# Rebalancing of the attention-weight transpose between the TensorE path and the VectorE-plus-DMA path, with new piece edges, a two-half layout of the moved squares, a single residual-input buffer and reordered slots

A Trainium2 kernel in raw Bass, reviewed for correctness before it was run.

## The reference

~~~python
import numpy as np
import jax
import jax.numpy as jnp
def _softmax(x, axis=-1):
    return jax.nn.softmax(x, axis=axis)
def _gelu(x):
    return jax.nn.gelu(x, approximate=True)
def _silu(x):
    return jax.nn.silu(x)
def _sigmoid(x):
    return jax.nn.sigmoid(x)
def _layernorm(x, axis=-1, eps=1e-05):
    m = jnp.mean(x, axis=axis, keepdims=True)
    v = jnp.var(x, axis=axis, keepdims=True)
    return (x - m) / jnp.sqrt(v + eps)
def _scatter_add(tgt, idx, src, axis=0):
    return tgt.at[idx].add(src)
def _segment_sum(src, seg, n):
    return jax.ops.segment_sum(src, seg, n)
kernel_name = 'mk_adj_resnorm_d1_adj_r2_15dd5a'
def setup_inputs(seed: int=0):
    np.random.seed(seed)
    _w = jnp.asarray
    def _rec_inputs():
        import jax
        import jax.numpy as jnp
        _gk = jax.random.key(seed)
        x = -1.394e-06 + 0.9999 * jax.random.normal(jax.random.fold_in(_gk, 1), (4096, 256), jnp.float32)
        _a = jax.random.bernoulli(jax.random.fold_in(_gk, 2), 0.00390625, (4096, 4096))
        _a = jnp.logical_or(_a, jnp.swapaxes(_a, -1, -2))
        _a = jnp.logical_or(_a, jnp.eye(4096, dtype=bool))
        adj = _a
        return (x, adj)
    x, adj = _rec_inputs()
    def _L0_gnn_setup():
        import jax, jax.numpy as jnp
        import numpy as np
        import math
        N = 4096
        D_IN = 256
        LOCAL_D = 256
        GLOBAL_D = 256
        key = jax.random.key(seed)
        ks = jax.random.split(key, 16)
        s = 1.0 / math.sqrt(D_IN)
        adj = jax.random.bernoulli(ks[0], 0.01, (N, N))
        adj = adj | jnp.eye(N, dtype=bool)
        return {'adj_matrix': adj, 'x': jax.random.normal(ks[1], (N, D_IN), jnp.float32), 'masked_x': jax.random.normal(ks[2], (N, D_IN), jnp.float32), 'Wlq': jax.random.normal(ks[3], (D_IN, LOCAL_D), jnp.float32) * s, 'Wlk': jax.random.normal(ks[4], (D_IN, LOCAL_D), jnp.float32) * s, 'Wlv': jax.random.normal(ks[5], (D_IN, D_IN), jnp.float32) * s, 'blv': jax.random.normal(ks[6], (D_IN,), jnp.float32) * 0.01, 'Wgq': jax.random.normal(ks[7], (D_IN, GLOBAL_D), jnp.float32) * s, 'Wgk': jax.random.normal(ks[8], (D_IN, GLOBAL_D), jnp.float32) * s, 'Wgv': jax.random.normal(ks[9], (D_IN, D_IN), jnp.float32) * s, 'bgv': jax.random.normal(ks[10], (D_IN,), jnp.float32) * 0.01, 'Wes': jax.random.normal(ks[11], (D_IN, 1), jnp.float32) * s, 'Wev': jax.random.normal(ks[12], (D_IN, D_IN), jnp.float32) * s, 'bev': jax.random.normal(ks[13], (D_IN,), jnp.float32) * 0.01}
    _L0_gnn_all = _L0_gnn_setup()
    _L0_gnn_in = {k: v for k, v in _L0_gnn_all.items() if k in ('masked_x', 'Wlq', 'Wlk', 'Wlv', 'blv', 'Wgq', 'Wgk', 'Wgv', 'bgv', 'Wes', 'Wev', 'bev')}
    del _L0_gnn_all
    return {'x': x, 'adj': adj, 'L0_gnn_masked_x': _L0_gnn_in['masked_x'], 'L0_gnn_Wlq': _L0_gnn_in['Wlq'], 'L0_gnn_Wlk': _L0_gnn_in['Wlk'], 'L0_gnn_Wlv': _L0_gnn_in['Wlv'], 'L0_gnn_blv': _L0_gnn_in['blv'], 'L0_gnn_Wgq': _L0_gnn_in['Wgq'], 'L0_gnn_Wgk': _L0_gnn_in['Wgk'], 'L0_gnn_Wgv': _L0_gnn_in['Wgv'], 'L0_gnn_bgv': _L0_gnn_in['bgv'], 'L0_gnn_Wes': _L0_gnn_in['Wes'], 'L0_gnn_Wev': _L0_gnn_in['Wev'], 'L0_gnn_bev': _L0_gnn_in['bev']}
def reference(x, adj, L0_gnn_masked_x, L0_gnn_Wlq, L0_gnn_Wlk, L0_gnn_Wlv, L0_gnn_blv, L0_gnn_Wgq, L0_gnn_Wgk, L0_gnn_Wgv, L0_gnn_bgv, L0_gnn_Wes, L0_gnn_Wev, L0_gnn_bev):
    import jax
    import jax.numpy as jnp
    def _L0_gnn_ref(adj_matrix, x, masked_x, Wlq, Wlk, Wlv, blv, Wgq, Wgk, Wgv, bgv, Wes, Wev, bev):
        import jax, jax.numpy as jnp
        import numpy as np
        import math
        N = 4096
        D_IN = 256
        LOCAL_D = 256
        GLOBAL_D = 256
        scale = 1.0 / math.sqrt(D_IN)
        x_bar = jnp.mean(x, axis=0, keepdims=True)
        lQ = masked_x @ Wlq
        lK = x @ Wlk
        lV = x @ Wlv + blv
        gQ = masked_x @ Wgq
        gK = x_bar @ Wgk
        gV = x_bar @ Wgv + bgv
        es = masked_x @ Wes
        eV = masked_x @ Wev + bev
        local_scores = lQ @ lK.T * scale
        local_scores = jnp.where(adj_matrix, local_scores, jnp.float32(-1000000000.0))
        global_scores = gQ @ gK.T * scale
        max_score = jnp.maximum(jnp.max(local_scores, axis=1, keepdims=True), jnp.maximum(global_scores, es))
        le = jnp.exp(local_scores - max_score)
        ge = jnp.exp(global_scores - max_score)
        ee = jnp.exp(es - max_score)
        denom = jnp.sum(le, axis=-1, keepdims=True) + ge + ee
        res = le / denom @ lV + ge / denom * gV + ee / denom * eV
        x_recon = jnp.maximum(res, masked_x)
        return x_recon
    x = _layernorm(x + _L0_gnn_ref(adj, x, L0_gnn_masked_x, L0_gnn_Wlq, L0_gnn_Wlk, L0_gnn_Wlv, L0_gnn_blv, L0_gnn_Wgq, L0_gnn_Wgk, L0_gnn_Wgv, L0_gnn_bgv, L0_gnn_Wes, L0_gnn_Wev, L0_gnn_bev), axis=-1)
    return x
_drawn_inputs = setup_inputs
def setup_inputs(seed=0):
    import zlib
    import numpy as np
    out = dict(_drawn_inputs(seed))
    spreads = {}
    factors = {'L0_gnn_blv': 8.0,
     'L0_gnn_Wgq': 64.0,
     'L0_gnn_Wgk': 64.0,
     'L0_gnn_Wgv': 64.0,
     'L0_gnn_bgv': 64.0,
     'L0_gnn_Wes': 2.816,
     'L0_gnn_bev': 41.158}
    for name, (base, spread) in spreads.items():
        noise = np.random.default_rng([zlib.crc32(name.encode()), seed]).standard_normal(out[name].shape)
        drawn = base * np.exp(spread * noise) if base else spread * noise
        out[name] = jnp.asarray(drawn.astype(out[name].dtype))
    for name, factor in factors.items():
        out[name] = (out[name] * factor).astype(out[name].dtype)
    return out
~~~

## The kernel before

This version passed the check below.

~~~python
from contextlib import ExitStack
import concourse.bass as bass
from concourse import mybir
from concourse.alu_op_type import AluOpType as ALU
F32 = mybir.dt.float32
F32R = mybir.dt.float32r
U8 = mybir.dt.uint8
ACT = mybir.ActivationFunctionType
AX_X = mybir.AxisListType.X
P = 128
N = 4096
D = 256
C = D // P
TILES = N // P
PAIRS = TILES // 2
KEYS = 512
BLOCKS = N // KEYS
SUB = KEYS // P
EDGES = (0, 1, 3, 5, 8)
PIECES = len(EDGES) - 1
B = 32
QUADS = P // B
MOVED = 5
STAYED = BLOCKS - MOVED
MOVED_KEYS = MOVED * KEYS
MOVED_PIECES = PIECES - EDGES.index(STAYED)
PIECE_ORDER = ((2, 3), (0,), (1,))
MOVES = 16 * QUADS * (QUADS - 1)
SCALE = D ** -0.5
MASKED = 1.0e9
LOWEST = -3.0e38
EPS = 1.0e-5
S_BANK, T_BANK, O_BANK, M_BANK, E_BANK = 0, 2, 4, 6, 7
def back(i, par, n):
    return i - (n + 1 - par) // 2, (par - n) % 2
def exists(i):
    return not isinstance(i, int) or 0 <= i < PAIRS
def at_least(engine, semaphore, value):
    if not isinstance(value, int) or value > 0:
        engine.wait_ge(semaphore, value)
def piece_keys(piece):
    return slice(EDGES[piece] * KEYS, EDGES[piece + 1] * KEYS)
def is_last(i, par):
    return isinstance(i, int) and (i, par) == (PAIRS - 1, 1)
def stayed(i, par):
    return BLOCKS if is_last(i, par) else STAYED
def pieces_in_slot(i, par, j):
    if is_last(i, par):
        return (j,) if j < PIECES else ()
    return PIECE_ORDER[j] if j < len(PIECE_ORDER) else ()
def exps_before(i, par, piece):
    order = [p for j in range(BLOCKS) for p in pieces_in_slot(i, par, j)]
    return order.index(piece) + 1
def keep_apart(engine):
    engine.nop(nofuse=True)
def gnn_resnorm(nc, x, adj, masked_x, wlq, wlk, wlv, blv, wgq, wgk, wgv, bgv, wes, wev, bev, out):
    with ExitStack() as ctx:
        def sb(name, shape, dt, where=ctx):
            return where.enter_context(nc.sbuf_tensor(name, shape, dt))
        def sem(name):
            return ctx.enter_context(nc.semaphore(name))
        kt_hi = sb("kt_hi", [P, C, N], F32R)
        kt_lo = sb("kt_lo", [P, C, N], F32R)
        val = sb("val", [P, N // P, 2 * D], F32R)
        ident = sb("ident", [P, P], F32)
        we_hi = sb("we_hi", [P, C, D + 2], F32R)
        we_lo = sb("we_lo", [P, C, D + 2], F32R)
        bev_all = sb("bev_all", [P, D + 2], F32)
        gv = sb("gv", [P, D], F32)
        minus_half = sb("minus_half", [P, 1], F32)
        adj_in = [sb("adj_in0", [P, N], U8)]
        m_in = sb("m_in", [P, 2, D], F32)
        mt_hi = [sb(f"mt_hi{k}", [P, C, P], F32R) for k in range(2)]
        mt_lo = [sb(f"mt_lo{k}", [P, C, P], F32R) for k in range(2)]
        prep = ExitStack()
        x_in = [sb(f"x_in{k}", [P, SUB, D], F32, prep) for k in range(2)]
        xs_hi = [sb(f"xs_hi{k}", [P, C, KEYS], F32R, prep) for k in range(2)]
        xs_lo = [sb(f"xs_lo{k}", [P, C, KEYS], F32R, prep) for k in range(2)]
        raw = {k: sb(f"raw_{k}", [P, C, D], F32, prep) for k in ("wlq", "wlk", "wlv")}
        wk_t = sb("wk_t", [P, C, D], F32, prep)
        a_hi = sb("a_hi", [P, C, D], F32R, prep)
        a_lo = sb("a_lo", [P, C, D], F32R, prep)
        wv_hi = sb("wv_hi", [P, C, D], F32R, prep)
        wv_lo = sb("wv_lo", [P, C, D], F32R, prep)
        blv_all = sb("blv_all", [P, D], F32, prep)
        v_sum = sb("v_sum", [P, SUB, D], F32, prep)
        wq_t = sb("wq_t", [P, C, D], F32, prep)
        raw.update({k: sb(f"raw_{k}", [P, C, D], F32, prep) for k in ("wgq", "wgk", "wgv")})
        raw["we"] = sb("raw_we", [P, C, D + 2], F32, prep)
        bgv_all = sb("bgv_all", [P, D], F32, prep)
        xsum = sb("xsum", [P, C, BLOCKS], F32, prep)
        xtot = sb("xtot", [P, C], F32, prep)
        xmean = sb("xmean", [P, C, P], F32, prep)
        gk = sb("gk", [P, C], F32, prep)
        prep.close()
        score = [sb(f"score{k}", [P, N], F32) for k in range(2)]
        ev = [sb(f"ev{k}", [P, D + 2 + BLOCKS], F32) for k in range(2)]
        neg_max = [sb(f"neg_max{k}", [P, 1], F32) for k in range(2)]
        parts = [sb(f"parts{k}", [P, PIECES + 2], F32) for k in range(2)]
        adj_in.append(sb("adj_in1", [P, N], U8))
        den = sb("den", [P, 1], F32)
        rden = sb("rden", [P, 1], F32)
        stats = sb("stats", [P, 6], F32)
        mean_var = sb("mean_var", [P, 2], F32)
        var_eps = sb("var_eps", [P, 1], F32)
        rstd = sb("rstd", [P, 1], F32)
        acc = sb("acc", [P, D], F32)
        y = sb("y", [P, D], F32)
        pt_hi = [sb(f"pt_hi{k}", [P, KEYS], F32R) for k in range(2)]
        pt_lo = [sb(f"pt_lo{k}", [P, KEYS], F32R) for k in range(2)]
        turned = sb("turned", [P, QUADS, MOVED_KEYS // P, B], F32)
        fin_in = [sb(f"fin_in{k}", [P, 2, D], F32) for k in range(2)]
        ps = ctx.enter_context(nc.psum_tensor("ps", [P, 8, KEYS], F32))
        consts_ready = sem("consts_ready")
        wlq_loaded = sem("wlq_loaded")
        wlk_loaded = sem("wlk_loaded")
        wv_loaded = sem("wv_loaded")
        wg_loaded = sem("wg_loaded")
        x_loaded = [sem(f"x_loaded{k}") for k in range(2)]
        prep_pe = sem("prep_pe")
        prep_dve = sem("prep_dve")
        xt_ready = sem("xt_ready")
        xs_hi_ready = sem("xs_hi_ready")
        xs_ready = sem("xs_ready")
        v_ready = sem("v_ready")
        v_summed = sem("v_summed")
        v_hi_ready = sem("v_hi_ready")
        v_split = sem("v_split")
        k_ready = sem("k_ready")
        k_hi_ready = sem("k_hi_ready")
        k_split = sem("k_split")
        adj_loaded = [sem(f"adj_loaded{k}") for k in range(2)]
        m_loaded = sem("m_loaded")
        fin_loaded = [sem(f"fin_loaded{k}") for k in range(2)]
        out_stored = sem("out_stored")
        bias_ready = sem("bias_ready")
        s_ready = sem("s_ready")
        s_masked = sem("s_masked")
        max_ready = sem("max_ready")
        exp_ready = sem("exp_ready")
        ge_ready = sem("ge_ready")
        turned_ready = sem("turned_ready")
        moved = [sem(f"moved{k}") for k in range(2)]
        kept = sem("kept")
        t_ready = sem("t_ready")
        pt_hi_ready = sem("pt_hi_ready")
        pt_ready = sem("pt_ready")
        pv_done = sem("pv_done")
        mt_ready = sem("mt_ready")
        mt_hi_ready = sem("mt_hi_ready")
        mt_split = sem("mt_split")
        e_ready = sem("e_ready")
        e_copied = sem("e_copied")
        den_ready = sem("den_ready")
        rden_ready = sem("rden_ready")
        gv_added = sem("gv_added")
        o_used = sem("o_used")
        ev_used = sem("ev_used")
        res_ready = sem("res_ready")
        fin_used = sem("fin_used")
        stats_ready = sem("stats_ready")
        mean_ready = sem("mean_ready")
        y_ready = sem("y_ready")
        var_ready = sem("var_ready")
        rstd_ready = sem("rstd_ready")
        block = ctx.enter_context(nc.Block())
        x_blocks = x.rearrange("(b a p) d -> b p a d", a=SUB, p=P)
        m_pairs = masked_x.rearrange("(i a p) d -> i p a d", a=2, p=P)
        m_tiles = masked_x.rearrange("(t p) d -> t p d", p=P)
        x_tiles = x.rearrange("(t p) d -> t p d", p=P)
        adj_tiles = adj.rearrange("(t p) n -> t p n", p=P)
        out_tiles = out.rearrange("(t p) d -> t p d", p=P)
        def rows_by_chunk(w):
            return w.rearrange("(r p) n -> p r n", p=P)
        def one_row(b):
            return b.rearrange("(a n) -> a n", a=1)
        def squares(par):
            return score[par][:, N - MOVED_KEYS:].rearrange("p (a k q) -> p a k q", a=QUADS, q=B)
        def transposed(par, g, stays):
            if stays:
                return by_squares(ps[:, T_BANK + g % 2, :])
            return squares(par)[:, :, (g - STAYED) * SUB:(g - STAYED + 1) * SUB, :]
        def by_squares(flat):
            return flat.rearrange("p (k a q) -> p a k q", a=QUADS, q=B)
        @block.sync
        def _(sp):
            def load_x(b, par, i):
                sp.dma_start(x_in[par][:], x_blocks[b]).then_inc(x_loaded[par], 16)
            sp.dma_start(raw["wlq"][:], rows_by_chunk(wlq)).then_inc(wlq_loaded, 16)
            sp.dma_start(raw["wlk"][:], rows_by_chunk(wlk)).then_inc(wlk_loaded, 16)
            sp.dma_start(m_in[:], m_pairs[0]).then_inc(m_loaded, 16)
            load_x(0, 0, 0)
            sp.dma_start(raw["wlv"][:], rows_by_chunk(wlv)).then_inc(wv_loaded, 16)
            sp.dma_start(blv_all[:], one_row(blv).to_broadcast([P, D])).then_inc(wv_loaded, 16)
            sp.dma_start(bev_all[:, 0:D], one_row(bev).to_broadcast([P, D])).then_inc(wv_loaded, 16)
            load_x(1, 1, 0)
            for name, w in (("wgq", wgq), ("wgk", wgk), ("wgv", wgv)):
                sp.dma_start(raw[name][:], rows_by_chunk(w)).then_inc(wg_loaded, 16)
            sp.dma_start(raw["we"][:, :, 0:D], rows_by_chunk(wev)).then_inc(wg_loaded, 16)
            with nc.allow_non_contiguous_dma(reason="one column"):
                sp.dma_start(raw["we"][:, :, D + 1:D + 2], rows_by_chunk(wes)).then_inc(wg_loaded, 16)
            sp.dma_start(bgv_all[:], one_row(bgv).to_broadcast([P, D])).then_inc(wg_loaded, 16)
            with sp.Fori(0, BLOCKS // 2 - 1) as i:
                for par in range(2):
                    sp.wait_ge(xt_ready, 2 * i + par + 1)
                    load_x(2 * i + par + 2, par, i)
            sp.dma_start(adj_in[0][:], adj_tiles[0]).then_inc(adj_loaded[0], 16)
            sp.wait_ge(k_split, BLOCKS)
            sp.dma_start(adj_in[1][:], adj_tiles[1]).then_inc(adj_loaded[1], 16)
            def move(i, par):
                sp.wait_ge(turned_ready, MOVED_PIECES * (2 * i + par + 1))
                for a in range(QUADS):
                    for b in range(QUADS):
                        if b != a:
                            sp.dma_start(squares(par)[b * B:(b + 1) * B, a],
                                         turned[a * B:(a + 1) * B, b]).then_inc(moved[par], 16)
            def tile(i, par):
                t = 2 * i + par
                vi, vpar = back(i, par, 1)
                if exists(vi) and not is_last(vi, vpar):
                    move(vi, vpar)
                if exists(i + 1):
                    at_least(sp, bias_ready, PIECES * (t + 1))
                    sp.dma_start(adj_in[par][:], adj_tiles[t + 2]).then_inc(adj_loaded[par], 16)
                    if par == 0:
                        sp.wait_ge(mt_ready, i + 1)
                        sp.dma_start(m_in[:], m_pairs[i + 1]).then_inc(m_loaded, 16)
                if exists(i):
                    if isinstance(i, int) and t == 0:
                        sp.wait_ge(prep_dve, PREP_DVE)
                    at_least(sp, fin_used, t - 1)
                    sp.dma_start(fin_in[par][:, 0, :], m_tiles[t]).then_inc(fin_loaded[par], 16)
                    sp.dma_start(fin_in[par][:, 1, :], x_tiles[t]).then_inc(fin_loaded[par], 16)
                if exists(i - 1):
                    sp.wait_ge(y_ready, t - 1)
                    sp.dma_start(out_tiles[t - 2], y[:]).then_inc(out_stored, 16)
            for i in range(1):
                tile(i, 0)
                tile(i, 1)
            with sp.Fori(1, PAIRS - 1) as i:
                tile(i, 0)
                tile(i, 1)
            for i in (PAIRS - 1, PAIRS):
                tile(i, 0)
                tile(i, 1)
            sp.wait_ge(out_stored, 16 * (TILES + 1))
        @block.gpsimd
        def _(gp):
            gp.memset(ident[:], 0.0).then_inc(consts_ready, 1)
            gp.wait_ge(consts_ready, 1)
            gp.affine_select(out=ident[:], in_=ident[:], compare_op=ALU.not_equal, fill=1.0, base=0,
                             pattern=[[-1, P]], channel_multiplier=1).then_inc(consts_ready, 1)
            gp.memset(minus_half[:], -0.5).then_inc(consts_ready, 1)
            gp.memset(bev_all[:, D:D + 2], 0.0).then_inc(consts_ready, 1)
            def bias(i, par, piece):
                t = 2 * i + par
                if piece == 0:
                    gp.wait_ge(adj_loaded[par], 16 * (i + 1))
                cols = piece_keys(piece)
                if not isinstance(i, int) or i > 0:
                    if piece < PIECES - MOVED_PIECES:
                        gp.wait_ge(t_ready, STAYED * (t - 2) + EDGES[piece + 1])
                    else:
                        gp.wait_ge(pt_ready, BLOCKS * (t - 1))
                elif piece == 0 and par == 0:
                    gp.wait_ge(k_split, BLOCKS)
                keep_apart(gp)
                gp.tensor_scalar(score[par][:, cols], adj_in[par][:, cols], -1.0, MASKED,
                                 ALU.add, ALU.mult).then_inc(bias_ready, 1)
            def inverse_deviation(i, par):
                t = 2 * i + par
                gp.wait_ge(mean_ready, t + 1)
                keep_apart(gp)
                gp.tensor_scalar(var_eps[:], mean_var[:, 1:2], EPS, 1.0, ALU.add,
                                 ALU.mult).then_inc(var_ready, 1)
                gp.wait_ge(var_ready, t + 1)
                gp.tensor_tensor(rstd[:], var_eps[:], minus_half[:], ALU.pow).then_inc(rstd_ready, 1)
            def tile(i, par):
                ni, npar = back(i, par, -1)
                fi, fpar = back(i, par, 2)
                if exists(ni):
                    bias(ni, npar, 0)
                    bias(ni, npar, 1)
                if exists(fi):
                    inverse_deviation(fi, fpar)
                if exists(ni):
                    bias(ni, npar, 2)
                    bias(ni, npar, 3)
            for piece in range(PIECES):
                bias(0, 0, piece)
            tile(0, 0)
            tile(0, 1)
            with gp.Fori(1, PAIRS - 1) as i:
                tile(i, 0)
                tile(i, 1)
            for i in (PAIRS - 1, PAIRS):
                tile(i, 0)
                tile(i, 1)
        @block.tensor
        def _(pe):
            def three_passes(o, w_hi, w_lo, m_hi, m_lo, start, stop):
                pe.matmul(o, w_hi, m_hi, start=start, stop=False, skip_group_check=True)
                pe.matmul(o, w_hi, m_lo, start=False, stop=False, skip_group_check=True)
                return pe.matmul(o, w_lo, m_hi, start=False, stop=stop, skip_group_check=True)
            def transpose_weight(w, bank):
                for cc in range(C):
                    for r in range(C):
                        last = pe.transpose(ps[:, bank, cc * D + r * P:cc * D + (r + 1) * P],
                                            w[:, r, cc * P:(cc + 1) * P], ident[:])
                return last
            def transpose_masked_x(i):
                pe.wait_ge(m_loaded, 16 * (i + 1))
                at_least(pe, mt_split, 2 * i)
                for cc in range(C):
                    for a in range(2):
                        last = pe.transpose(ps[:, M_BANK, cc * D + a * P:cc * D + (a + 1) * P],
                                            m_in[:, a, cc * P:(cc + 1) * P], ident[:])
                last.then_inc(mt_ready, 1)
            pe.wait_ge(consts_ready, 2)
            pe.wait_ge(wlq_loaded, 16)
            transpose_weight(raw["wlq"], 4)
            pe.wait_ge(wlk_loaded, 16)
            transpose_weight(raw["wlk"], 5).then_inc(prep_pe, 1)
            transpose_masked_x(0)
            def x_transpose(b, par, i):
                pe.wait_ge(x_loaded[par], 16 * (i + 1))
                at_least(pe, xs_ready, b - 1)
                for cc in range(C):
                    for a in range(SUB):
                        last = pe.transpose(ps[:, 2 * par + cc, a * P:(a + 1) * P],
                                            x_in[par][:, a, cc * P:(cc + 1) * P], ident[:])
                last.then_inc(xt_ready, 1)
            def values(b, par):
                pe.wait_ge(xs_ready, b + 1)
                at_least(pe, v_summed, b)
                for a in range(SUB):
                    o = ps[:, O_BANK + a // 2, (a % 2) * D:(a % 2 + 1) * D]
                    rows = slice(a * P, (a + 1) * P)
                    for cc in range(C):
                        last = three_passes(o, xs_hi[par][:, cc, rows], xs_lo[par][:, cc, rows],
                                            wv_hi[:, cc, :], wv_lo[:, cc, :], cc == 0, cc == C - 1)
                last.then_inc(v_ready, 1)
            def keys(b, par):
                at_least(pe, k_split, b)
                for oc in range(C):
                    for cc in range(C):
                        cols = slice(oc * P, (oc + 1) * P)
                        last = three_passes(ps[:, M_BANK + oc, :], a_hi[:, cc, cols], a_lo[:, cc, cols],
                                            xs_hi[par][:, cc, :], xs_lo[par][:, cc, :], cc == 0,
                                            cc == C - 1)
                last.then_inc(k_ready, 1)
            x_transpose(0, 0, 0)
            pe.wait_ge(prep_dve, DVE_WT)
            for r in range(C):
                for cc in range(C):
                    last = pe.matmul(ps[:, 7, r * D:(r + 1) * D], wk_t[:, cc, r * P:(r + 1) * P],
                                     wq_t[:, cc, :], start=(cc == 0), stop=(cc == C - 1))
            last.then_inc(prep_pe, 1)
            pe.wait_ge(prep_dve, DVE_WV)
            x_transpose(1, 1, 0)
            values(0, 0)
            pe.wait_ge(prep_dve, DVE_A)
            pe.wait_ge(mt_split, 2)
            keys(0, 0)
            with pe.Fori(0, BLOCKS // 2 - 1) as i:
                x_transpose(2 * i + 2, 0, i + 1)
                values(2 * i + 1, 1)
                keys(2 * i + 1, 1)
                x_transpose(2 * i + 3, 1, i + 1)
                values(2 * i + 2, 0)
                keys(2 * i + 2, 0)
            values(BLOCKS - 1, 1)
            keys(BLOCKS - 1, 1)
            def global_key(j):
                if j == 0:
                    pe.wait_ge(wg_loaded, 16 * 6)
                    transpose_weight(raw["wgq"], 2)
                    pe.wait_ge(prep_dve, DVE_MEAN)
                    pe.wait_ge(v_summed, BLOCKS)
                    for oc in range(C):
                        for cc in range(C):
                            pe.matmul(ps[:, 4, oc:oc + 1], raw["wgk"][:, cc, oc * P:(oc + 1) * P],
                                      xmean[:, cc, 0:1], start=(cc == 0), stop=(cc == C - 1))
                    for cc in range(C):
                        last = pe.matmul(ps[:, 5, 0:D], xmean[:, cc, :], raw["wgv"][:, cc, :],
                                         start=(cc == 0), stop=(cc == C - 1))
                    last.then_inc(prep_pe, 1)
                if j == 2:
                    pe.wait_ge(prep_dve, DVE_GK)
                    for oc in range(C):
                        for cc in range(C):
                            last = pe.matmul(ps[:, 3, oc:oc + 1], wq_t[:, cc, oc * P:(oc + 1) * P],
                                             gk[:, cc:cc + 1], start=(cc == 0), stop=(cc == C - 1))
                    last.then_inc(prep_pe, 1)
            def scores(i, par, j):
                s = 2 * BLOCKS * i + BLOCKS * par + j
                if j == 0:
                    pe.wait_ge(mt_split, 2 * i + par + 1)
                if isinstance(i, int) and i == 0 and par == 0:
                    pe.wait_ge(k_split, j + 1)
                at_least(pe, s_masked, s - 1)
                for cc in range(C):
                    block_keys = slice(j * KEYS, (j + 1) * KEYS)
                    last = three_passes(ps[:, S_BANK + j % 2, :], mt_hi[par][:, cc, :],
                                        mt_lo[par][:, cc, :], kt_hi[:, cc, block_keys],
                                        kt_lo[:, cc, block_keys], cc == 0, cc == C - 1)
                last.then_inc(s_ready, 1)
            def transpose_weights(i, par, g):
                u = 2 * BLOCKS * i + BLOCKS * par + g
                if g in EDGES:
                    piece = EDGES.index(g)
                    pe.wait_ge(exp_ready, PIECES * (2 * i + par) + exps_before(i, par, piece))
                if g >= 2:
                    pe.wait_ge(pt_ready, u - 1)
                else:
                    at_least(pe, pt_ready, u - g - MOVED)
                for k in range(SUB):
                    last = pe.transpose(ps[:, T_BANK + g % 2, k * P:(k + 1) * P],
                                        score[par][:, g * KEYS + k * P:g * KEYS + (k + 1) * P],
                                        ident[:])
                last.then_inc(t_ready, 1)
            def weigh_values(i, par, g):
                u = 2 * BLOCKS * i + BLOCKS * par + g
                pe.wait_ge(pt_ready, u + 1)
                if g == 0:
                    at_least(pe, o_used, 2 * i + par)
                for k in range(SUB):
                    chunk = g * SUB + k
                    w = slice(k * P, (k + 1) * P)
                    pe.matmul(ps[:, O_BANK + par, :], pt_hi[g % 2][:, w], val[:, chunk, :],
                              start=(chunk == 0), stop=False, skip_group_check=True)
                    last = pe.matmul(ps[:, O_BANK + par, 0:D], pt_lo[g % 2][:, w], val[:, chunk, 0:D],
                                     start=False, stop=(chunk == N // P - 1), skip_group_check=True)
                last.then_inc(pv_done, 1)
            def self_values(i, par):
                if isinstance(i, int) and i == 0 and par == 0:
                    pe.wait_ge(prep_dve, PREP_DVE)
                at_least(pe, e_copied, 2 * i + par)
                for cc in range(C):
                    last = three_passes(ps[:, E_BANK, 0:D + 2], mt_hi[par][:, cc, :],
                                        mt_lo[par][:, cc, :], we_hi[:, cc, :], we_lo[:, cc, :],
                                        cc == 0, cc == C - 1)
                last.then_inc(e_ready, 1)
            def slot(i, par, j):
                if exists(i):
                    scores(i, par, j)
                ti, tpar = back(i, par, 1 if j >= 3 else 2)
                if exists(ti) and (j - 3) % BLOCKS < stayed(ti, tpar):
                    transpose_weights(ti, tpar, (j - 3) % BLOCKS)
                vi, vpar = back(i, par, 1 if j >= 4 else 2)
                if exists(vi):
                    weigh_values(vi, vpar, (j - 4) % BLOCKS)
                if isinstance(i, int) and i == 0 and par == 0:
                    global_key(j)
                if j == 4 and exists(i):
                    self_values(i, par)
                if par == 1 and j == 5 and exists(i) and exists(i + 1):
                    transpose_masked_x(i + 1)
            def pair(i):
                for par in range(2):
                    for j in range(BLOCKS):
                        slot(i, par, j)
            pair(0)
            with pe.Fori(1, PAIRS - 1) as i:
                pair(i)
            pair(PAIRS - 1)
            pair(PAIRS)
        @block.scalar
        def _(act):
            def x_hi(b, par):
                act.wait_ge(xt_ready, b + 1)
                at_least(act, k_ready, b - 1)
                for cc in range(C):
                    last = act.activation(xs_hi[par][:, cc, :], ps[:, 2 * par + cc, :], ACT.Copy,
                                          accum_out=xsum[:, cc, bass.ds(b, 1)])
                last.then_inc(xs_hi_ready, 1)
            def v_hi(b, par):
                act.wait_ge(v_summed, b + 1)
                act.activation(val[:, bass.ds(b * SUB, SUB), 0:D], v_sum[:],
                               ACT.Copy).then_inc(v_hi_ready, 1)
            def k_hi(b, par):
                act.wait_ge(k_ready, b + 1)
                act.activation(kt_hi[:, :, bass.ds(b * KEYS, KEYS)], ps[:, M_BANK:M_BANK + 2, :],
                               ACT.Copy).then_inc(k_hi_ready, 1)
            x_hi(0, 0)
            x_hi(1, 1)
            v_hi(0, 0)
            k_hi(0, 0)
            with act.Fori(0, BLOCKS // 2 - 1) as i:
                x_hi(2 * i + 2, 0)
                v_hi(2 * i + 1, 1)
                k_hi(2 * i + 1, 1)
                x_hi(2 * i + 3, 1)
                v_hi(2 * i + 2, 0)
                k_hi(2 * i + 2, 0)
            v_hi(BLOCKS - 1, 1)
            k_hi(BLOCKS - 1, 1)
            def exps(i, par, piece):
                t = 2 * i + par
                if exps_before(i, par, piece) == 1:
                    act.wait_ge(max_ready, t + 1)
                    at_least(act, ev_used, t)
                    act.activation(parts[par][:, PIECES:PIECES + 2], ev[par][:, D:D + 2], ACT.Exp,
                                   bias=neg_max[par][:]).then_inc(ge_ready, 1)
                cols = piece_keys(piece)
                act.activation(score[par][:, cols], score[par][:, cols], ACT.Exp,
                               bias=neg_max[par][:],
                               accum_out=parts[par][:, piece:piece + 1]).then_inc(exp_ready, 1)
            def keep(i, par):
                act.wait_ge(turned_ready, MOVED_PIECES * (2 * i + par + 1))
                for a in range(QUADS):
                    rows = slice(a * B, (a + 1) * B)
                    act.activation(squares(par)[rows, a], turned[rows, a], ACT.Copy).then_inc(kept, 1)
            def weights_hi(i, par, g):
                u = 2 * BLOCKS * i + BLOCKS * par + g
                if g < stayed(i, par):
                    act.wait_ge(t_ready, STAYED * (2 * i + par) + g + 1)
                elif g == STAYED:
                    act.wait_ge(moved[par], MOVES * (i + 1))
                    act.wait_ge(kept, QUADS * (2 * i + par + 1))
                at_least(act, pv_done, u - 1)
                act.activation(by_squares(pt_hi[g % 2][:]), transposed(par, g, g < stayed(i, par)),
                               ACT.Copy).then_inc(pt_hi_ready, 1)
            def slot(i, par, j):
                pi, ppar = back(i, par, 1)
                ti, tpar = back(i, par, 1 if j >= 3 else 2)
                if exists(ti):
                    weights_hi(ti, tpar, (j - 3) % BLOCKS)
                if exists(pi):
                    for piece in pieces_in_slot(pi, ppar, j):
                        exps(pi, ppar, piece)
                    if j == 2 and not is_last(pi, ppar):
                        keep(pi, ppar)
            def pair(i):
                for par in range(2):
                    for j in range(BLOCKS):
                        slot(i, par, j)
            pair(0)
            with act.Fori(1, PAIRS - 1) as i:
                pair(i)
            pair(PAIRS - 1)
            pair(PAIRS)
        @block.vector
        def _(dve):
            def split_masked_x(i, par):
                t = 2 * i + par
                mine = ps[:, M_BANK, :].rearrange("p (c n) -> p c n", c=C)[:, :, par * P:(par + 1) * P]
                dve.wait_ge(mt_ready, i + 1)
                if not isinstance(i, int) or i > 0:
                    dve.wait_ge(s_ready, BLOCKS * (t - 1))
                dve.tensor_copy(mt_hi[par][:], mine).then_inc(mt_hi_ready, 1)
                dve.wait_ge(mt_hi_ready, t + 1)
                dve.tensor_tensor(mt_lo[par][:], mine, mt_hi[par][:].bitcast(F32),
                                  ALU.subtract).then_inc(mt_split, 1)
            dve.memset(xtot[:, 0:1], 0.0).then_inc(o_used, 1)
            dve.memset(xtot[:, 1:2], 0.0).then_inc(ev_used, 1)
            dve.memset(gk[:, 0:1], 0.0).then_inc(out_stored, 16)
            steps = [0]
            def step(ins):
                steps[0] += 1
                ins.then_inc(prep_dve, 1)
                dve.wait_ge(prep_dve, steps[0])
            def at(mark):
                assert steps[0] == mark, (steps[0], mark)
            two = "p (c n) -> p c n"
            dve.wait_ge(prep_pe, 1)
            step(dve.tensor_copy(wq_t[:], ps[:, 4, :].rearrange(two, c=C)))
            step(dve.tensor_copy(wk_t[:], ps[:, 5, :].rearrange(two, c=C)))
            at(DVE_WT)
            dve.wait_ge(wv_loaded, 16 * 3)
            step(dve.tensor_copy(wv_hi[:], raw["wlv"][:]))
            step(dve.tensor_tensor(wv_lo[:], raw["wlv"][:], wv_hi[:].bitcast(F32), ALU.subtract))
            at(DVE_WV)
            def x_lo(b, par):
                dve.wait_ge(xs_hi_ready, b + 1)
                dve.tensor_tensor(xs_lo[par][:], ps[:, 2 * par:2 * par + 2, :],
                                  xs_hi[par][:].bitcast(F32), ALU.subtract).then_inc(xs_ready, 1)
            def v_add(b):
                dve.wait_ge(v_ready, b + 1)
                at_least(dve, v_split, b)
                dve.tensor_tensor(v_sum[:].rearrange("p (b a) n -> p b a n", a=2),
                                  ps[:, O_BANK:O_BANK + 2, :].rearrange("p b (a n) -> p b a n", a=2),
                                  blv_all[:].unsqueeze(1).unsqueeze(1).to_broadcast([P, 2, 2, D]),
                                  ALU.add).then_inc(v_summed, 1)
            def v_lo(b):
                dve.wait_ge(v_hi_ready, b + 1)
                chunks = bass.ds(b * SUB, SUB)
                dve.tensor_tensor(val[:, chunks, D:2 * D], v_sum[:], val[:, chunks, 0:D].bitcast(F32),
                                  ALU.subtract).then_inc(v_split, 1)
            def k_lo(b):
                dve.wait_ge(k_hi_ready, b + 1)
                cols = bass.ds(b * KEYS, KEYS)
                dve.tensor_tensor(kt_lo[:, :, cols], ps[:, M_BANK:M_BANK + 2, :],
                                  kt_hi[:, :, cols].bitcast(F32), ALU.subtract).then_inc(k_split, 1)
            x_lo(0, 0)
            dve.wait_ge(prep_pe, 2)
            a_psum = ps[:, 7, :].rearrange(two, c=C)
            step(dve.tensor_scalar(a_hi[:], a_psum, SCALE, None, ALU.mult))
            step(dve.scalar_tensor_tensor(a_lo[:], a_psum, SCALE, a_hi[:].bitcast(F32), ALU.mult,
                                          ALU.subtract))
            at(DVE_A)
            split_masked_x(0, 0)
            split_masked_x(0, 1)
            x_lo(1, 1)
            v_add(0)
            v_lo(0)
            k_lo(0)
            with dve.Fori(0, BLOCKS // 2 - 1) as i:
                x_lo(2 * i + 2, 0)
                v_add(2 * i + 1)
                v_lo(2 * i + 1)
                k_lo(2 * i + 1)
                x_lo(2 * i + 3, 1)
                v_add(2 * i + 2)
                v_lo(2 * i + 2)
                k_lo(2 * i + 2)
            step(dve.tensor_reduce(xtot[:], xsum[:], AX_X, ALU.add))
            for cc in range(C):
                step(dve.tensor_scalar(xmean[:, cc, :], xtot[:, cc:cc + 1].to_broadcast([P, P]),
                                       1.0 / N, None, ALU.mult))
            at(DVE_MEAN)
            v_add(BLOCKS - 1)
            v_lo(BLOCKS - 1)
            k_lo(BLOCKS - 1)
            def global_key(j):
                if j == 1:
                    dve.wait_ge(prep_pe, 3)
                    step(dve.tensor_copy(wq_t[:], ps[:, 2, :].rearrange(two, c=C)))
                    step(dve.tensor_copy(gk[:], ps[:, 4, 0:C]))
                    at(DVE_GK)
                    step(dve.tensor_tensor(gv[:], ps[:, 5, 0:D], bgv_all[:], ALU.add))
                if j == 3:
                    dve.wait_ge(prep_pe, 4)
                    step(dve.tensor_scalar(raw["we"][:, :, D:D + 1], ps[:, 3, 0:C].rearrange(
                        "p (c n) -> p c n", n=1), SCALE, None, ALU.mult))
                    step(dve.tensor_copy(we_hi[:], raw["we"][:]))
                    step(dve.tensor_tensor(we_lo[:], raw["we"][:], we_hi[:].bitcast(F32),
                                           ALU.subtract))
                    at(PREP_DVE)
            def mask_scores(i, par, j):
                s = 2 * BLOCKS * i + BLOCKS * par + j
                dve.wait_ge(s_ready, s + 1)
                if j in EDGES:
                    dve.wait_ge(bias_ready, PIECES * (2 * i + par) + EDGES.index(j) + 1)
                keep_apart(dve)
                mine = score[par][:, j * KEYS:(j + 1) * KEYS]
                dve.tensor_tensor_reduce(mine, ps[:, S_BANK + j % 2, :], mine, 1.0, LOWEST, ALU.add,
                                         ALU.max, ev[par][:, D + 2 + j:D + 3 + j]).then_inc(s_masked, 1)
            def row_max(i, par):
                t = 2 * i + par
                dve.wait_ge(s_masked, BLOCKS * (t + 1))
                dve.wait_ge(e_copied, t + 1)
                dve.tensor_reduce(neg_max[par][:], ev[par][:, D:], AX_X, ALU.max,
                                  negate=True).then_inc(max_ready, 1)
            def add_self_bias(i, par):
                t = 2 * i + par
                dve.wait_ge(e_ready, t + 1)
                at_least(dve, ev_used, t)
                dve.tensor_tensor(ev[par][:, 0:D + 2], ps[:, E_BANK, 0:D + 2], bev_all[:],
                                  ALU.add).then_inc(e_copied, 1)
            def turn_squares(i, par, n):
                t = 2 * i + par
                piece = PIECES - MOVED_PIECES + n
                dve.wait_ge(exp_ready, PIECES * t + exps_before(i, par, piece))
                if n == 0:
                    at_least(dve, kept, QUADS * t)
                    if par == 1:
                        dve.wait_ge(moved[0], MOVES * (i + 1))
                    else:
                        at_least(dve, moved[1], MOVES * i)
                chunks = slice((EDGES[piece] - STAYED) * SUB, (EDGES[piece + 1] - STAYED) * SUB)
                dve.transpose(turned[:, :, chunks, :].rearrange("p b k q -> p k b q"),
                              score[par][:, piece_keys(piece)].rearrange(
                                  "p (k b q) -> p k b q", b=QUADS, q=B)).then_inc(turned_ready, 1)
            def weights_lo(i, par, g):
                u = 2 * BLOCKS * i + BLOCKS * par + g
                dve.wait_ge(pt_hi_ready, u + 1)
                dve.tensor_tensor(by_squares(pt_lo[g % 2][:]), transposed(par, g, g < stayed(i, par)),
                                  by_squares(pt_hi[g % 2][:].bitcast(F32)),
                                  ALU.subtract).then_inc(pt_ready, 1)
            def finish(i, par, j):
                t = 2 * i + par
                o = ps[:, O_BANK + par, :]
                m_row, x_row = fin_in[par][:, 0, :], fin_in[par][:, 1, :]
                if j == 4:
                    dve.wait_ge(exp_ready, PIECES * (t + 1))
                    dve.tensor_reduce(den[:], parts[par][:], AX_X, ALU.add).then_inc(den_ready, 1)
                    dve.wait_ge(den_ready, t + 1)
                    dve.reciprocal(rden[:], den[:]).then_inc(rden_ready, 1)
                    dve.wait_ge(pv_done, BLOCKS * (t + 1))
                    dve.scalar_tensor_tensor(acc[:], gv[:], parts[par][:, PIECES:PIECES + 1],
                                             o[:, 0:D], ALU.mult, ALU.add).then_inc(gv_added, 1)
                    dve.wait_ge(gv_added, t + 1)
                    dve.tensor_tensor(acc[:], o[:, D:2 * D], acc[:], ALU.add).then_inc(o_used, 1)
                if j == 5:
                    dve.wait_ge(o_used, t + 2)
                    dve.scalar_tensor_tensor(acc[:], ev[par][:, 0:D], parts[par][:, PIECES + 1:PIECES + 2],
                                             acc[:], ALU.mult, ALU.add).then_inc(ev_used, 1)
                    dve.wait_ge(ev_used, t + 2)
                    dve.wait_ge(rden_ready, t + 1)
                    dve.wait_ge(fin_loaded[par], 32 * (i + 1))
                    dve.scalar_tensor_tensor(acc[:], acc[:], rden[:], m_row, ALU.mult,
                                             ALU.max).then_inc(res_ready, 1)
                    dve.wait_ge(res_ready, t + 1)
                    dve.tensor_tensor(acc[:], acc[:], x_row, ALU.add).then_inc(fin_used, 1)
                if j == 6:
                    dve.wait_ge(fin_used, t + 1)
                    dve.bn_stats(stats[:], acc[:]).then_inc(stats_ready, 1)
                    dve.wait_ge(stats_ready, t + 1)
                    keep_apart(dve)
                    dve.bn_aggr(mean_var[:], stats[:]).then_inc(mean_ready, 1)
                if j == 7:
                    dve.wait_ge(rstd_ready, t + 1)
                    dve.wait_ge(out_stored, 16 * (t + 1))
                    dve.tensor_scalar(y[:], acc[:], mean_var[:, 0:1], rstd[:], ALU.subtract,
                                      ALU.mult).then_inc(y_ready, 1)
            def slot(i, par, j):
                if isinstance(i, int) and i == 0 and par == 0:
                    global_key(j)
                if par == 1 and j == 7 and exists(i) and exists(i + 1):
                    split_masked_x(i + 1, 0)
                if par == 0 and j == 1 and exists(i) and not (isinstance(i, int) and i == 0):
                    split_masked_x(i, 1)
                pi, ppar = back(i, par, 1)
                if 1 <= j <= MOVED_PIECES and exists(pi) and not is_last(pi, ppar):
                    turn_squares(pi, ppar, j - 1)
                if exists(i):
                    mask_scores(i, par, j)
                    if j == BLOCKS - 1:
                        row_max(i, par)
                ti, tpar = back(i, par, 1 if j >= 3 else 2)
                if exists(ti):
                    weights_lo(ti, tpar, (j - 3) % BLOCKS)
                if j == 6 and exists(i):
                    add_self_bias(i, par)
                fi, fpar = back(i, par, 2)
                if exists(fi):
                    finish(fi, fpar, j)
            def pair(i):
                for par in range(2):
                    for j in range(BLOCKS):
                        slot(i, par, j)
            pair(0)
            with dve.Fori(1, PAIRS - 1) as i:
                pair(i)
            pair(PAIRS - 1)
            pair(PAIRS)
DVE_WT = 2
DVE_WV = 4
DVE_A = 6
DVE_MEAN = 9
DVE_GK = 11
PREP_DVE = 15
_INS = ['x', 'adj', 'L0_gnn_masked_x', 'L0_gnn_Wlq', 'L0_gnn_Wlk', 'L0_gnn_Wlv', 'L0_gnn_blv',
        'L0_gnn_Wgq', 'L0_gnn_Wgk', 'L0_gnn_Wgv', 'L0_gnn_bgv', 'L0_gnn_Wes', 'L0_gnn_Wev', 'L0_gnn_bev']
def kernel(**inputs):
    import numpy as _np
    import concourse.bacc as _bacc
    from concourse import mybir as _mybir
    from concourse.bass_utils import run_bass_kernel_spmd as _run
    nc = _bacc.Bacc("TRN2", target_bir_lowering=False, num_devices=1)
    arrays, args = {}, []
    for name in _INS:
        a = _np.ascontiguousarray(inputs[name])
        arrays[f"in_{name}_dram"] = a
        args.append(nc.dram_tensor(f"in_{name}_dram", a.shape, _mybir.dt.from_np(a.dtype), kind="ExternalInput").ap())
    o = nc.dram_tensor("out_0_dram", (N, D), F32, kind="ExternalOutput").ap()
    gnn_resnorm(nc, *args, o)
    r = _run(nc, [arrays], core_ids=[0])
    return r.results[0]["out_0_dram"]
~~~

## The change

The change sends six of the eight key blocks of each tile, instead of five, through the VectorE 32x32 transpose and the SBUF-to-SBUF moves, so TensorE transposes only two. The moved squares are stored in two halves, so that GPSIMD can write the next mask bias over the first half while the second is still being read. The extra 2 KiB per partition for `turned` comes from making `fin_in` one buffer that is loaded a tile later. The masked-x transpose and its splits move to other slots, and VectorE handles moved blocks before it masks scores.

~~~diff
--- before.py
+++ after.py
@@ -15,17 +15,20 @@
 PAIRS = TILES // 2
 KEYS = 512
 BLOCKS = N // KEYS
 SUB = KEYS // P
-EDGES = (0, 1, 3, 5, 8)
+EDGES = (0, 2, 4, 6, 8)
 PIECES = len(EDGES) - 1
 B = 32
 QUADS = P // B
-MOVED = 5
+MOVED = 6
 STAYED = BLOCKS - MOVED
 MOVED_KEYS = MOVED * KEYS
 MOVED_PIECES = PIECES - EDGES.index(STAYED)
-PIECE_ORDER = ((2, 3), (0,), (1,))
+PIECE_ORDER = ((1, 2, 3), (0,))
+TURNS = ((), (0, 1, 2))
+HALVES = 2
+HALF = MOVED // HALVES
 MOVES = 16 * QUADS * (QUADS - 1)
 SCALE = D ** -0.5
 MASKED = 1.0e9
 LOWEST = -3.0e38
@@ -107,10 +110,10 @@
         acc = sb("acc", [P, D], F32)
         y = sb("y", [P, D], F32)
         pt_hi = [sb(f"pt_hi{k}", [P, KEYS], F32R) for k in range(2)]
         pt_lo = [sb(f"pt_lo{k}", [P, KEYS], F32R) for k in range(2)]
-        turned = sb("turned", [P, QUADS, MOVED_KEYS // P, B], F32)
-        fin_in = [sb(f"fin_in{k}", [P, 2, D], F32) for k in range(2)]
+        turned = sb("turned", [P, QUADS, HALVES, HALF * SUB, B], F32)
+        fin_in = sb("fin_in", [P, 2, D], F32)
         ps = ctx.enter_context(nc.psum_tensor("ps", [P, 8, KEYS], F32))
         consts_ready = sem("consts_ready")
         wlq_loaded = sem("wlq_loaded")
         wlk_loaded = sem("wlk_loaded")
@@ -130,9 +133,9 @@
         k_hi_ready = sem("k_hi_ready")
         k_split = sem("k_split")
         adj_loaded = [sem(f"adj_loaded{k}") for k in range(2)]
         m_loaded = sem("m_loaded")
-        fin_loaded = [sem(f"fin_loaded{k}") for k in range(2)]
+        fin_loaded = sem("fin_loaded")
         out_stored = sem("out_stored")
         bias_ready = sem("bias_ready")
         s_ready = sem("s_ready")
         s_masked = sem("s_masked")
@@ -174,13 +177,15 @@
             return w.rearrange("(r p) n -> p r n", p=P)
         def one_row(b):
             return b.rearrange("(a n) -> a n", a=1)
         def squares(par):
-            return score[par][:, N - MOVED_KEYS:].rearrange("p (a k q) -> p a k q", a=QUADS, q=B)
+            return score[par][:, N - MOVED_KEYS:].rearrange("p (h a k q) -> p h a k q", h=HALVES,
+                                                            a=QUADS, q=B)
         def transposed(par, g, stays):
             if stays:
                 return by_squares(ps[:, T_BANK + g % 2, :])
-            return squares(par)[:, :, (g - STAYED) * SUB:(g - STAYED + 1) * SUB, :]
+            half, n = divmod(g - STAYED, HALF)
+            return squares(par)[:, half, :, n * SUB:(n + 1) * SUB, :]
         def by_squares(flat):
             return flat.rearrange("p (k a q) -> p a k q", a=QUADS, q=B)
         @block.sync
         def _(sp):
@@ -208,13 +213,13 @@
             sp.wait_ge(k_split, BLOCKS)
             sp.dma_start(adj_in[1][:], adj_tiles[1]).then_inc(adj_loaded[1], 16)
             def move(i, par):
                 sp.wait_ge(turned_ready, MOVED_PIECES * (2 * i + par + 1))
-                for a in range(QUADS):
-                    for b in range(QUADS):
-                        if b != a:
-                            sp.dma_start(squares(par)[b * B:(b + 1) * B, a],
-                                         turned[a * B:(a + 1) * B, b]).then_inc(moved[par], 16)
+                for shift in range(1, QUADS):
+                    for a in range(QUADS):
+                        b = (a + shift) % QUADS
+                        sp.dma_start(squares(par)[b * B:(b + 1) * B, :, a],
+                                     turned[a * B:(a + 1) * B, b]).then_inc(moved[par], 16)
             def tile(i, par):
                 t = 2 * i + par
                 vi, vpar = back(i, par, 1)
                 if exists(vi) and not is_last(vi, vpar):
@@ -224,14 +229,14 @@
                     sp.dma_start(adj_in[par][:], adj_tiles[t + 2]).then_inc(adj_loaded[par], 16)
                     if par == 0:
                         sp.wait_ge(mt_ready, i + 1)
                         sp.dma_start(m_in[:], m_pairs[i + 1]).then_inc(m_loaded, 16)
-                if exists(i):
-                    if isinstance(i, int) and t == 0:
+                if exists(vi):
+                    if isinstance(i, int) and t == 1:
                         sp.wait_ge(prep_dve, PREP_DVE)
                     at_least(sp, fin_used, t - 1)
-                    sp.dma_start(fin_in[par][:, 0, :], m_tiles[t]).then_inc(fin_loaded[par], 16)
-                    sp.dma_start(fin_in[par][:, 1, :], x_tiles[t]).then_inc(fin_loaded[par], 16)
+                    sp.dma_start(fin_in[:, 0, :], m_tiles[t - 1]).then_inc(fin_loaded, 16)
+                    sp.dma_start(fin_in[:, 1, :], x_tiles[t - 1]).then_inc(fin_loaded, 16)
                 if exists(i - 1):
                     sp.wait_ge(y_ready, t - 1)
                     sp.dma_start(out_tiles[t - 2], y[:]).then_inc(out_stored, 16)
             for i in range(1):
@@ -259,8 +264,10 @@
                 cols = piece_keys(piece)
                 if not isinstance(i, int) or i > 0:
                     if piece < PIECES - MOVED_PIECES:
                         gp.wait_ge(t_ready, STAYED * (t - 2) + EDGES[piece + 1])
+                    elif EDGES[piece + 1] <= STAYED + HALF:
+                        gp.wait_ge(pt_ready, BLOCKS * (t - 2) + STAYED + HALF)
                     else:
                         gp.wait_ge(pt_ready, BLOCKS * (t - 1))
                 elif piece == 0 and par == 0:
                     gp.wait_ge(k_split, BLOCKS)
@@ -278,15 +285,15 @@
             def tile(i, par):
                 ni, npar = back(i, par, -1)
                 fi, fpar = back(i, par, 2)
                 if exists(ni):
-                    bias(ni, npar, 0)
-                    bias(ni, npar, 1)
+                    for piece in range(PIECES - MOVED_PIECES):
+                        bias(ni, npar, piece)
                 if exists(fi):
                     inverse_deviation(fi, fpar)
                 if exists(ni):
-                    bias(ni, npar, 2)
-                    bias(ni, npar, 3)
+                    for piece in range(PIECES - MOVED_PIECES, PIECES):
+                        bias(ni, npar, piece)
             for piece in range(PIECES):
                 bias(0, 0, piece)
             tile(0, 0)
             tile(0, 1)
@@ -453,9 +460,9 @@
                 if isinstance(i, int) and i == 0 and par == 0:
                     global_key(j)
                 if j == 4 and exists(i):
                     self_values(i, par)
-                if par == 1 and j == 5 and exists(i) and exists(i + 1):
+                if par == 1 and j == 2 and exists(i) and exists(i + 1):
                     transpose_masked_x(i + 1)
             def pair(i):
                 for par in range(2):
                     for j in range(BLOCKS):
@@ -509,9 +516,9 @@
             def keep(i, par):
                 act.wait_ge(turned_ready, MOVED_PIECES * (2 * i + par + 1))
                 for a in range(QUADS):
                     rows = slice(a * B, (a + 1) * B)
-                    act.activation(squares(par)[rows, a], turned[rows, a], ACT.Copy).then_inc(kept, 1)
+                    act.activation(squares(par)[rows, :, a], turned[rows, a], ACT.Copy).then_inc(kept, 1)
             def weights_hi(i, par, g):
                 u = 2 * BLOCKS * i + BLOCKS * par + g
                 if g < stayed(i, par):
                     act.wait_ge(t_ready, STAYED * (2 * i + par) + g + 1)
@@ -668,9 +675,10 @@
                         dve.wait_ge(moved[0], MOVES * (i + 1))
                     else:
                         at_least(dve, moved[1], MOVES * i)
                 chunks = slice((EDGES[piece] - STAYED) * SUB, (EDGES[piece + 1] - STAYED) * SUB)
-                dve.transpose(turned[:, :, chunks, :].rearrange("p b k q -> p k b q"),
+                squares_out = turned[:].rearrange("p b h k q -> p b (h k) q")[:, :, chunks, :]
+                dve.transpose(squares_out.rearrange("p b k q -> p k b q"),
                               score[par][:, piece_keys(piece)].rearrange(
                                   "p (k b q) -> p k b q", b=QUADS, q=B)).then_inc(turned_ready, 1)
             def weights_lo(i, par, g):
                 u = 2 * BLOCKS * i + BLOCKS * par + g
@@ -680,9 +688,9 @@
                                   ALU.subtract).then_inc(pt_ready, 1)
             def finish(i, par, j):
                 t = 2 * i + par
                 o = ps[:, O_BANK + par, :]
-                m_row, x_row = fin_in[par][:, 0, :], fin_in[par][:, 1, :]
+                m_row, x_row = fin_in[:, 0, :], fin_in[:, 1, :]
                 if j == 4:
                     dve.wait_ge(exp_ready, PIECES * (t + 1))
                     dve.tensor_reduce(den[:], parts[par][:], AX_X, ALU.add).then_inc(den_ready, 1)
                     dve.wait_ge(den_ready, t + 1)
@@ -697,9 +705,9 @@
                     dve.scalar_tensor_tensor(acc[:], ev[par][:, 0:D], parts[par][:, PIECES + 1:PIECES + 2],
                                              acc[:], ALU.mult, ALU.add).then_inc(ev_used, 1)
                     dve.wait_ge(ev_used, t + 2)
                     dve.wait_ge(rden_ready, t + 1)
-                    dve.wait_ge(fin_loaded[par], 32 * (i + 1))
+                    dve.wait_ge(fin_loaded, 32 * (t + 1))
                     dve.scalar_tensor_tensor(acc[:], acc[:], rden[:], m_row, ALU.mult,
                                              ALU.max).then_inc(res_ready, 1)
                     dve.wait_ge(res_ready, t + 1)
                     dve.tensor_tensor(acc[:], acc[:], x_row, ALU.add).then_inc(fin_used, 1)
@@ -716,21 +724,25 @@
                                       ALU.mult).then_inc(y_ready, 1)
             def slot(i, par, j):
                 if isinstance(i, int) and i == 0 and par == 0:
                     global_key(j)
-                if par == 1 and j == 7 and exists(i) and exists(i + 1):
+                if par == 1 and j == 3 and exists(i) and exists(i + 1):
                     split_masked_x(i + 1, 0)
-                if par == 0 and j == 1 and exists(i) and not (isinstance(i, int) and i == 0):
+                if par == 0 and j == 3 and exists(i) and not (isinstance(i, int) and i == 0):
                     split_masked_x(i, 1)
                 pi, ppar = back(i, par, 1)
-                if 1 <= j <= MOVED_PIECES and exists(pi) and not is_last(pi, ppar):
-                    turn_squares(pi, ppar, j - 1)
+                if j < len(TURNS) and exists(pi) and not is_last(pi, ppar):
+                    for n in TURNS[j]:
+                        turn_squares(pi, ppar, n)
+                ti, tpar = back(i, par, 1 if j >= 3 else 2)
+                comes_first = (j - 3) % BLOCKS >= stayed(ti, tpar)
+                if exists(ti) and comes_first:
+                    weights_lo(ti, tpar, (j - 3) % BLOCKS)
                 if exists(i):
                     mask_scores(i, par, j)
                     if j == BLOCKS - 1:
                         row_max(i, par)
-                ti, tpar = back(i, par, 1 if j >= 3 else 2)
-                if exists(ti):
+                if exists(ti) and not comes_first:
                     weights_lo(ti, tpar, (j - 3) % BLOCKS)
                 if j == 6 and exists(i):
                     add_self_bias(i, par)
                 fi, fpar = back(i, par, 2)
~~~

## The check

The check is the build for the chip, then a run in the instruction-level simulator with its race detector on. The run must end, and the outputs must be finite and agree with the reference within bounds. The ways it can end:

A. it passes
B. a data race: two accesses to the same memory (SBUF, PSUM or DRAM) that nothing orders, a PSUM bank conflict among them
C. a semaphore race: a wait that different increments can meet, or an increment or clear that is not ordered with a wait and can change what the wait sees
D. deadlock or hang: instructions wait on each other for ever, whether the build finds the cycle, the simulator stops, or the run times out
E. NaN or inf turns up in an output or on the way
F. wrong values: finite, but they differ from the reference by more than the check allows
G. a read of memory that was never written or still holds another tile's data, or an access out of bounds
H. the build refuses the kernel: no space, an operand or instruction that the hardware rules do not allow, or a check of the builder such as low-precision accumulation
I. the chip stops the program with an error

## The review, before the run

Tiles are numbered t = 2i+par, and "step t" is the engine program of that pair and parity.

**Geometry (safe).** `squares(par)` views score columns 1024..4095 as h=2, a=4, k=12, q=32, which is 3072 columns. `turned` is `[P, 4, 2, 12, 32]`. The transpose chunks for pieces 1, 2, 3 are 0:8, 8:16 and 16:24 of the merged `(h k)`, so all 24 are written. `turned[32a+r, b, k, q]` holds query 32a+q and key 128k+32b+r. Each DMA copies it to `squares(par)[b rows, :, a]`. Twelve DMAs and four `keep` copies cover every destination. `divmod(g - STAYED, HALF)` gives half 0 for g=2..4 and half 1 for g=5..7. Both sides of each move and copy are [32, 2, 12, 32].

**Space (safe).** `turned` grows from 10240 to 12288 bytes and `fin_in` shrinks from 4096 to 2048, so the sum is unchanged. `turned` lies over old prep buffers, but its first write, at step 1 slot 1, follows VectorE's waits on `prep_pe` 3 and 4 and its own prep steps.

**Early bias over half 0 (least trusted).** Half 0 is columns 1024..2559. Bias piece 1 writes 1024..2047 after `gp.wait_ge(pt_ready, BLOCKS * (t - 2) + STAYED + HALF)`, that is, 8(t-2)+5.
- At that count g=0..4 of tile t-2 have been read by VectorE. ScalarE read them earlier, because `weights_lo` waits on `pt_hi_ready`.
- g=5..7 read only columns 2560 and up.
- Piece 2 (2048..3071) straddles the halves and takes the full wait 8(t-1). Piece 3 does too.
- The DMA writes are ordered through `moved`, ScalarE, `pt_hi_ready` and `pt_ready`.

**Interleaved destinations.** The moves and `keep` now write two runs 1536 columns apart, and bounding ranges of different writers overlap. The exact bytes are disjoint. The prep loads into `raw["we"][:, :, 0:D]` and `[:, :, D+1:D+2]` already interleaved this way in the passing version.

**`turned` reuse (safe).** The first transpose of a tile waits for `kept` at QUADS*t and the previous tile's full 192 on `moved`. `move` and `keep` wait for 3(t+1) on `turned_ready`, so all score pieces have been read before squares overwrite them.

**T banks (safe).** `u - g - MOVED` is 8(t-1)+2 for g<2, exactly the previous tile's two reads. The last tile keeps eight TensorE transposes; its `t_ready` base is 2*31=62, matching the earlier increments.

**exp order (safe).** The order is 1, 2, 3, 0, so piece 0 waits for count 4 and transposes for 1, 2, 3. The last tile uses natural order.

**`fin_in` (safe).** The load for t-1 waits for `fin_used` t-1, so tile t-2 is finished with it. `finish` waits for 32(t+1) on the single semaphore, and later loads cannot start before that use. Tile 31 is loaded at step 32.

**Masked x (safe).** `transpose_masked_x(i+1)` waits for `mt_split` 2(i+1). The second of those splits now occurs at step 2i slot 3, before TensorE's step 2i+1 slot 2. Each split waits for `s_ready` 8(t-1), past the last score and self-value read of tile t-2. M_BANK has no other user then, because `k_split` 8 was passed in step 0.

**Deadlock.** VectorE's early `weights_lo` needs ScalarE in the same slot, which needs `weigh_values` for u-2 in TensorE's previous slot, which needs `weights_lo` two slots back. At slot 5, `moved` depends on SP, which needs `turned_ready` from slot 1 and `y_ready` from the previous step. Bias pieces 2 and 3 wait for g=7, done at slot 2 before `mask_scores`; block 4 needs piece 2 at slot 4. GPSIMD takes only piece 0 before `inverse_deviation`, so `rstd_ready` does not wait on later moved blocks. No cycle was found.

**Numerics.** Moves are exact fp32 copies; only the denominator's partial sums are regrouped.

Chances: A 92%, B 3%, C 1%, D 1%, E 0.3%, F 1%, G 0.5%, H 1%, I 0.2%.

Forecast: A

## The result

The version passed the check.

## Which parts matter

Each of these was run through the same check:

- the change without its part at lines 111 to 178 (from `turned = sb("turned", [P, QUADS, MOVED_KEYS // P, B], F32)`) of the kernel before: was refused by the build ("AssertionError: ran out of SBUF while allocating tensor fin_in1 (dt.float32[128, 2, 256]); need 2048B, have 800B (base=228544, top=229344) /   line 779, in kernel: gnn_resnorm(nc, *args, o) /   line 115, in gnn_resnorm: fin_in = [sb(f"fin_in{k}", [P, 2, D], F32) for k in range(2)]")
- the change without its part at lines 182 to 233 (from `return squares(par)[:, :, (g - STAYED) * SUB:(g - STAYED + 1) * SUB, :`) of the kernel before: was refused by the build ("IndexError: too many indices for AP: access pattern is 2-dimensional, but 3 were indexed /   line 779, in kernel: gnn_resnorm(nc, *args, o) /   line 189, in gnn_resnorm: @block.sync")
- the change without its part at lines 457 to 672 (from `if par == 1 and j == 5 and exists(i) and exists(i + 1):`) of the kernel before: was refused by the build ("AssertionError: activation free size mismatch: AP[0] has 1536 elements per partition, AP[1] has 768 elements per partition /   line 545, in _: pair(0) /   line 544, in pair: slot(i, par, j)")

## Why

Each place below is argued from the code. The full change has one run, and it passed. The three runs with a part left out were all refused at build time, so they say nothing about ordering.

**Early bias over half 0.** With the new layout, `squares(par)[:, half, :, n * SUB:(n + 1) * SUB, :]` makes a moved block read only its own half.
- Half 0 is columns 1024..2559 and serves g=2..4. Half 1 serves g=5..7.
- GPSIMD writes piece 1 (1024..2047) after `gp.wait_ge(pt_ready, BLOCKS * (t - 2) + STAYED + HALF)`, which is 8(t-2)+5. That is the count once g=4 of tile t-2 has been read.
- `weights_lo` waits for `pt_hi_ready`, so ScalarE's read is covered too.
- Piece 2 (2048..3071) straddles the halves. The test `EDGES[piece + 1] <= STAYED + HALF` is 6 <= 5 and fails, so it takes the full wait 8(t-1).
- Letting piece 2 use the early wait would set GPSIMD writing 2560..3071 while g=5..7 may still be reading it, a data race (not run).

**`rstd` order on GPSIMD.** Pieces 2 and 3 of tile t+1 need g=7 of tile t-1. VectorE reaches that at slot 2 of step t+1.
- `inverse_deviation` for tile t-2 feeds the `rstd_ready` wait at VectorE's slot 7 of step t, which comes earlier in VectorE's code.
- Of tile t+1's bias pieces, only `range(PIECES - MOVED_PIECES)`, which is piece 0, precedes it on GPSIMD.
- With all four pieces first, VectorE's earlier slot 7 would wait on GPSIMD, while GPSIMD waited for VectorE's later slot 2: a deadlock (not run).

**`turned` and the moves.** A tile's first transpose waits for `kept` at 4t and, on the other parity's `moved`, for 192 per tile of that parity up to the previous tile. Both `move` and `keep` wait for `MOVED_PIECES * (2 * i + par + 1)`, so all moved score columns have been read before squares land on them. A tile's twelve moves share one semaphore, but the reader waits for that tile's whole 192. The next moves on that semaphore, those of tile t+2, come after bias pieces that wait for `pt_ready` 8(t+1), so they cannot fill the count early, and the order in which the twelve land does not matter.

**Single `fin_in`.** The load of tile t-1 follows `at_least(sp, fin_used, t - 1)`, so tile t-2 is finished with the buffer. `dve.wait_ge(fin_loaded, 32 * (t + 1))` cannot be met by a later load, because that load waits for this use.

**Masked x.** Each split after the first pair's waits for `s_ready` 8(t-1), after tile t-2's scores and self values; the first pair is split in the preparation, before any scores. The TensorE transpose waits for `mt_split` 2(i+1). For i > 0 the second of those splits is at slot 3 of VectorE's step 2i, ahead of slot 2 of TensorE's step 2i+1.

**What the part-out runs decide.**
- With the old allocations, `MOVED = 6` makes `turned` 12288 bytes, and the second residual buffer needs 2048 bytes with 800 left. The single `fin_in` is therefore needed for space.
- With the old `keep`, index `a` falls on the new half dimension: 4·12·32 = 1536 elements against 2·12·32 = 768, the two sizes in the message.
- The IndexError fits `fin_in[par][:, 0, :]` applied to what is now one tensor. The message names no line inside the sync block, so that reading is an inference.

**Not settled.** No run tested a shortened wait or another order of slots. No run shows that handling moved blocks before `mask_scores` is needed, and none measures speed.

## On a chip

Nothing shown ran on a chip, so speed and the actual timing of the moves beside the engines stay open. The Trainium skill's page "PSUM — Partial Sum Buffer" says the hardware does not arbitrate when two engines touch one bank and quadrant at the same time but raises an error, so on a chip the semaphore order worked out from the code has to hold under real timing.

## The review in hindsight

The review was right. The deciding step was the early bias: it put numbers on both sides ("Half 0 is columns 1024..2559", count 8(t-2)+5, and "Piece 2 (2048..3071) straddles the halves and takes the full wait 8(t-1)"). That is the earlier overwrite the change introduces, and the columns answer it.

Its space count ("the sum is unchanged") fits the build message: with two residual buffers the allocator stopped 2048 against 800, so one buffer fits. Its statement that both sides of each move and copy are [32, 2, 12, 32] gives the 768 elements of the `turned` side in the refused `keep`.

The deadlock paragraph also found the point that matters, that GPSIMD takes only piece 0 before `inverse_deviation`. It did not spell out the cycle that putting pieces 2 and 3 first would close. The paragraph on the moves did not say why twelve transfers may share one semaphore, which rests on the full wait of 192 and on the next moves of that parity not starting before it is met.

## What to carry to other kernels

When a wait is weakened so that a buffer can be overwritten sooner, write down the column range of the writer and of every remaining reader, and check a piece that straddles the boundary separately. When a layout gains a dimension, every index into it at or behind the new dimension must change together; here the old `keep` indexing was refused at build. When DMAs share a semaphore, the Trainium skill's page "DMA: Bandwidth & Descriptors" says an intermediate count does not tell which bytes have landed, so the wait must be for the full total, and it must also be checked that no later DMA on that semaphore can fill that count early.
